# Attention layer with layer norms and one selected feed-forward expert

A Trainium2 kernel in raw Bass for eight cores, and a series of changes to it. Each change is traced through the code, then its result is given.

Each of eight cores handles alternate query rows of one batch element and walks four query blocks of eight head pairs, with projections, output and feed-forward work filled in between the score and value matmuls. `make_order` builds one fixed list of work for each engine by sorting items on estimated times, or on step numbers for TensorE, and each engine then runs its list in program order. TensorE does matmuls and lead transposes, VectorE statistics, evictions and normalisation, ScalarE exponentials, roots and evictions, Pool weight loads, diagonal masks and bias splitting, and the sync queue most DMAs. Projection units alternate between the two banks of `pj`, and a unit waits for the eviction of the unit two before it. Every cross-engine order, and each order between Pool's own cores, comes from explicit semaphore counts, many of them derived from the sorted lists.

## The inputs

The reference program's inputs, by name, type and shape, before any split over the cores:

~~~text
L0_attn_x: float32 [4, 4096, 1024]
L0_attn_Wq: float32 [1024, 1024]
L0_attn_bq: float32 [1024]
L0_attn_Wk: float32 [1024, 1024]
L0_attn_bk: float32 [1024]
L0_attn_Wv: float32 [1024, 1024]
L0_attn_bv: float32 [1024]
L0_attn_Wp: float32 [1024, 1024]
L0_attn_bp: float32 [1024]
L0_ffn_W: float32 [8, 1024, 1024]
L0_ffn_b: float32 [8, 1024]
L0_ffn_logits: float32 [8]
L0_ffn_u: float32 [8]
~~~

## The kernel

This version passes the check below. Parts that the changes do not touch are left out, as marked.

~~~python
import numpy as np
import ml_dtypes
import concourse.bass as bass
import concourse.mybir as mybir
from concourse.bass_utils import run_bass_kernel_spmd
from concourse.bass_core_rust import IndirectOffsetOnAxis
F32 = mybir.dt.float32
BF16 = mybir.dt.bfloat16
I32 = mybir.dt.int32
AF = mybir.ActivationFunctionType
ALU = mybir.AluOpType
AX = mybir.AxisListType
B, T, C, H, D = 4, 4096, 1024, 16, 64
KT = 3072
TQ = 2048
NT = 4
EPS = 1e-5
SBUF_LOW = 2176
SBUF_HIGH = 229368
LOG8 = float(np.log(8.0))
BAND = 86
N0 = [0, 84, 170, 256, 340, 426]
DIAG = [[0], [1], [2, 5], [3, 4]]
def host_masks(r):
    m = np.zeros((128, 6, BAND), dtype=np.float32)
    for j in range(6):
        key = 128 * j + np.arange(128)
        pos = 4 * (key // 3) + key % 3
        query = 2 * (N0[j] + np.arange(BAND)) + r
        m[:, j, :] = pos[:, None] <= query[None, :]
    return np.ascontiguousarray(m.reshape(128, 6 * BAND))
def steps_of(t):
    full = [[(c, 0, 512, 0)] for c in range(6 * t)]
    diag = []
    for js in DIAG:
        off, parts = 0, []
        for j in js:
            parts.append((6 * t + j, N0[j], 512 - N0[j], off))
            off += 512 - N0[j]
        diag.append(parts)
    return full + diag
STEPS = []
FIRST, LAST = [], []
for _t in range(NT):
    for _hp in range(8):
        FIRST.append(len(STEPS) // 2)
        STEPS += [(8 * _t + _hp, parts) for parts in steps_of(_t)]
        LAST.append(len(STEPS) // 2 - 1)
NP = len(STEPS) // 2
BASE = [FIRST[8 * t] for t in range(NT)]
COUNT = [LAST[8 * t + 7] + 1 - FIRST[8 * t] for t in range(NT)]
TAIL = [12, 13, 14, 15]
def masked(s):
    k, parts = STEPS[s]
    return parts[0][0] >= 6 * (k // 8)
def unit_us(u):
    return {"K": 1.32, "Q": 1.73, "V": 1.73, "N": 0.4, "C": 0.2, "O": 1.73, "F": 1.73}[u[0]]
def proj_units(n):
    q = [("Q", n, e) for e in range(8)]
    k0, k1 = [[("K", g, e) for e in range(8)] for g in (2 * n, 2 * n + 1)]
    v0, v1 = [[("V", g, sc, eh) for sc in range(3) for eh in range(2)] for g in (2 * n, 2 * n + 1)]
    k0 = k0[:3] + [("N", "Q", n, 0)] + k0[3:6] + [("N", "Q", n, 1)] + k0[6:]
    v0 = v0[:3] + [("N", "K", 2 * n, 0)] + v0[3:5] + [("N", "K", 2 * n, 1)] + v0[5:]
    v1 = v1[:2] + [("N", "K", 2 * n + 1, 0)] + v1[2:4] + [("N", "K", 2 * n + 1, 1)] + v1[4:] + [("C", n)]
    return q + k0 + v0 + k1 + v1
def lead_units():
    t = [("T", i) for i in range(10)]
    k0, k1 = [[("K", g, e) for e in range(8)] for g in (0, 1)]
    q = [("Q", 0, e) for e in range(8)]
    v = [("V", g, sc, eh) for g in (0, 1) for sc in range(3) for eh in range(2)]
    out = t[:3] + k0[:2] + t[3:4] + k0[2:4] + t[4:5] + k0[4:6] + t[5:6] + k0[6:]
    out += k1[:1] + t[6:7] + k1[1:3] + t[7:8] + k1[3:4] + [("N", "K", 0, 0)] + k1[4:5] + t[8:9] + k1[5:7] + t[9:]
    out += k1[7:] + [("N", "K", 0, 1)] + q[:4] + [("N", "K", 1, 0)] + q[4:] + [("N", "K", 1, 1)]
    out += v[:2] + [("N", "Q", 0, 0)] + v[2:5] + [("N", "Q", 0, 1)] + v[5:8] + [("C", 0)] + v[8:]
    return out
def post_units():
    o = [[("O", s, eh) for eh in range(2)] for s in range(16)]
    f = [[("F", s, eh) for eh in range(2)] for s in range(16)]
    mid = o[0] + o[1]
    for s in range(2, 12):
        mid += o[s] + f[s - 2]
    mid += f[10] + f[11]
    return mid
def spread(units, first, count):
    total = sum(unit_us(u) for u in units)
    out, done = {}, 0.0
    for u in units:
        n = 8 if u[0] in "KQVOF" else 1
        for c in range(n):
            here = out.setdefault(first + int(count * done / total), [])
            if here and here[-1][0] == u:
                here[-1] = (u, here[-1][1], c + 1)
            else:
                here.append((u, c, c + 1))
            done += unit_us(u) / n
    return out
def whole(u):
    return (u, 0, 8 if u[0] in "KQVOF" else 1)
def step_us(s):
    return sum(w for _, _, w, _ in STEPS[s][1]) / 512
def clock(fills):
    begin, end, now = [], {}, 0.0
    for m in range(NP):
        begin.append(now)
        wide = step_us(2 * m) + step_us(2 * m + 1)
        pe = 0.2 + 0.22 * wide
        for u, c0, c1 in fills.get(m, []):
            pe += unit_us(u) * (c1 - c0) / whole(u)[2]
            end[u] = now + pe
        pe += 0.1 + 0.44 * wide
        now += max(pe, 0.2 + 1.07 * wide)
    begin.append(now)
    return begin, end
def token_tiles():
    def kv(g):
        return [("kv", 384 * g + 128 * i, g % 2, 128 * i) for i in range(3)]
    def qt(n):
        return [("q", 512 * n + 128 * i, 2, 128 * i) for i in range(4)]
    out = kv(0) + kv(1) + qt(0)
    for n in range(1, 4):
        out += qt(n) + kv(2 * n) + kv(2 * n + 1)
    return out
TILES = token_tiles()
Q_TILE = [6, 10, 20, 30]
KV_TILE = [0, 3, 14, 17, 24, 27, 34, 37]
def make_order():
    ln = {i: 5.0 + 2.7 * i for i in range(10)}
    lead, end, now = lead_units(), {}, 0.0
    for u in lead:
        if u[0] == "T":
            now = max(now, ln[u[1]] + 4.3)
        now += 0.8 if u[0] == "T" else unit_us(u)
        end[u] = now
    lead_us = now + 1.0
    ln = {i: x - lead_us for i, x in ln.items()}
    end = {u: x - lead_us for u, x in end.items()}
    fills = {}
    for t in range(3):
        fills.update(spread(proj_units(t + 1), BASE[t], COUNT[t] * 0.94))
    fills.update(spread(post_units(), BASE[3] + 1, COUNT[3] * 0.98))
    begin, fill_end = clock(fills)
    end.update(fill_end)
    start = [begin[BASE[t]] for t in range(NT)] + [begin[NP]]
    ln.update({10 + i: end["Q", 0, 7] - 2.0 + 4.0 * i for i in range(4)})
    ln.update({14 + i: end["V", 1, 1, 1] + 4.0 * i for i in range(6)})
    for t in (0, 1):
        q_free, kv_free = end["Q", t + 1, 7], end["V", 2 * t + 2, 2, 1]
        ln.update({Q_TILE[t + 2] + i: max(q_free - 4.0, ln[Q_TILE[t + 2] - 1] + 4.0) + 4.2 * i for i in range(4)})
        ln.update({KV_TILE[2 * t + 4] + i: max(kv_free - 4.0, ln[KV_TILE[2 * t + 4] - 1] + 4.0) + 4.2 * i for i in range(3)})
        ln.update({KV_TILE[2 * t + 5] + i: start[t + 1] - 2.0 + 5.0 * i for i in range(3)})
    pe, dve, act, pool, sp = [], [], [], [], []
    for i, u in enumerate(lead):
        if u[0] == "T":
            pe.append((-200.0 + i, "turnin", u[1]))
        else:
            pe.append((-200.0 + i, "unit", whole(u)))
    for m in range(NP):
        pe.append((m, "qk", m))
        for i, u in enumerate(fills.get(m, [])):
            pe.append((m + 0.1 + 0.01 * i, "unit", u))
        pe.append((m + 1.5, "pv", m))
    for i, s in enumerate(TAIL):
        pe.append((NP + 2.0 + 0.1 * i, "tailo", s))
        pe.append((NP + 3.0 + 0.1 * i, "tailf", s))
    squared = z_free = f_free = -200.0
    for u, x in end.items():
        if u[0] == "T":
            act.append((x + 0.1, "feature", u[1]))
        elif u[0] in "KQ":
            by_act = (u[1] // 2 if u[0] == "K" else u[1]) < 3
            (act if by_act else dve).append((x + 0.1, "evict", u))
        elif u[0] == "V":
            dve.append((x + 0.1, "evict", u))
        elif u[0] == "N":
            e4 = end[u[1], u[2], 4 * u[3] + 3]
            dve.append((max(e4 + 1.0, squared + 0.4), "square", u))
            squared = x
            dve.append((x + 0.1, "norm", u))
            if u[1:] in (("K", 3, 1), ("K", 5, 1), ("K", 7, 1), ("Q", 0, 1)):
                dve.append((x + 0.6, "bound", u[2] // 2))
        elif u[0] == "C":
            dve.append((x + 0.1, "cmax", u[1]))
            act.append((x + 0.6, "croot", u[1]))
            dve.append((x + 1.4, "negc", u[1]))
        elif u[0] == "O":
            x = max(x, z_free)
            dve.append((x + 0.2, "zadd", u[1:]))
            if u[2] == 1:
                z_free = x + 1.2 + 5.6
                dve.append((x + 1.2, "zstat", u[1]))
                act.append((x + 1.2 + 4.0, "zroot", u[1]))
                dve.append((x + 1.2 + 5.5, "x1", u[1]))
                act.append((x + 1.2 + 10.0, "x1root", u[1]))
                dve.append((x + 1.2 + 11.5, "ln3", u[1]))
                sp.append((x + 1.2 + 12.5, "turn", u[1]))
        elif u[0] == "F":
            x = max(x, f_free)
            dve.append((x + 0.2, "fadd", u[1:]))
            if u[2] == 1:
                f_free = x + 1.2 + 6.1
                dve.append((x + 1.2, "fstat", u[1]))
                act.append((x + 1.2 + 4.0, "froot", u[1]))
                dve.append((x + 1.2 + 6.0, "final", u[1]))
                sp.append((x + 1.2 + 9.0, "store", u[1]))
                if u[1] + 4 < 16:
                    sp.append((x + 1.2 + 12.0, "resid", u[1] + 4))
    for s in range(4):
        sp.append((start[3] - 1.0 + 0.01 * s, "resid", s))
    for i in range(40):
        x = ln[i]
        dve.append((x, "stats", i))
        if i < 10:
            act.append((x + 2.0, "rstd", i))
            dve.append((x + 3.3, "apply", i))
        else:
            act.append((x + 2.4, "rstd", i))
            dve.append((x + 4.3, "apply", i))
            sp.append((x + 5.3, "feature", i))
            if i + 3 < 40:
                sp.append((x + 5.4, "token", i + 3))
    sp.append((-400.0, "consts", 0))
    for i in range(10):
        sp.append((-399.0 + i, "token", i))
    sp.append((-393.5, "consts", 1))
    for i in range(3):
        sp.append((-250.0 + i, "token", 10 + i))
    dve.append((-400.0, "fixed", 0))
    act.append((-400.0, "warm", 0))
    act.append((ln[9] + 3.0, "gumbel", 0))
    dve.append((ln[9] + 12.0, "select", 0))
    dve.append((ln[39] + 4.4, "ones", 0))
    for m in range(NP):
        for a in range(2):
            x = begin[m] + 0.4 + 1.1 * a
            act.append((x, "exp", 2 * m + a))
            if masked(2 * m + a):
                pool.append((x + 1.1, "mask", 2 * m + a))
    for k in range(32):
        x = begin[LAST[k] + 2] if LAST[k] + 2 <= NP else begin[NP] + 1.0
        dve.append((x, "ycopy", k))
        by = sp if k < 31 else act
        by.append((x + 1.4, "zrow", k))
        dve.append((x + 4.2, "zinv", k))
        by.append((x + 4.6, "zout", k))
        by.append((x + 7.6, "zback", k))
        dve.append((x + 13.5, "ynorm", k))
    at = begin[NP] + 16.0
    z_at, x_at, f_at, last_at = [0.0, 1.4, 5.2, 9.0], [2.8, 6.6, 10.4, 12.8], [15.2, 18.6, 22.0, 26.0], [17.4, 21.0, 24.5, 28.3]
    for j, s in enumerate(TAIL):
        dve.append((at + z_at[j], "tailz", s))
        act.append((at + z_at[j] + 1.4, "tailzroot", s))
        dve.append((at + x_at[j], "tailx", s))
        act.append((at + x_at[j] + 2.4, "tailln", s))
        sp.append((at + x_at[j] + 4.5, "turn", s))
        dve.append((at + f_at[j], "tailfs", s))
        act.append((at + f_at[j] + 1.4, "tailfroot", s))
        dve.append((at + last_at[j], "taillast", s))
        act.append((at + last_at[j] + 0.6, "tailout", s))
        sp.append((at + last_at[j] + 1.2, "tailstore", s))
    for i in range(3):
        pool.append((begin[FIRST[30]] + 1.0 + 9.0 * i, "biasrow", i))
    pool.append((-400.0, "weights", 0))
    pool.append((end["Q", 3, 7] + 0.5, "wp", 0))
    pool.append((end["K", 7, 7] + 0.5, "wf", 0))
    pool.append((end["V", 7, 2, 1] + 0.5, "bf", 0))
    sp.append((end["V", 7, 2, 1] + 0.5, "biases", 0))
    return [sorted(q, key=lambda item: item[0]) for q in (pe, dve, act, pool, sp)]
PE_Q, DVE_Q, ACT_Q, POOL_Q, SP_Q = make_order()
def numbers(queue, *kinds):
    out = {}
    for _, kind, key in queue:
        if kind in kinds:
            out[key] = len(out) + 1
    return out
UNITS = [part[0] for _, kind, part in PE_Q if kind == "unit" and part[1] == 0]
UNIT_N = {u: i + 1 for i, u in enumerate(UNITS)}
EVD_N = numbers(DVE_Q, "evict")
EVA_N = numbers(ACT_Q, "evict")
SQ_N = numbers(DVE_Q, "square")
SQUARES = list(SQ_N)
NORM_N = numbers(DVE_Q, "norm")
MASK_N = numbers(POOL_Q, "mask")
ZADD_N = numbers(DVE_Q, "zadd")
FADD_N = numbers(DVE_Q, "fadd")
BROWS = 16
def build_nc():
    nc = bass.Bass("TRN2", target_bir_lowering=False, dynamic_dma_scratch_size=2048)
    xq_d = nc.dram_tensor("xq", [TQ, C], F32, kind="ExternalInput").ap()
    xkv_d = nc.dram_tensor("xkv", [KT, C], F32, kind="ExternalInput").ap()
    wq_d = nc.dram_tensor("wq", [C, C], F32, kind="ExternalInput").ap()
    wk_d = nc.dram_tensor("wk", [C, C], F32, kind="ExternalInput").ap()
    wv_d = nc.dram_tensor("wv", [C, C], F32, kind="ExternalInput").ap()
    wp_d = nc.dram_tensor("wp", [C, C], F32, kind="ExternalInput").ap()
    bq_d = nc.dram_tensor("bq", [128, 8], F32, kind="ExternalInput").ap()
    bk_d = nc.dram_tensor("bk", [128, 8], F32, kind="ExternalInput").ap()
    bv_d = nc.dram_tensor("bv", [1, C], F32, kind="ExternalInput").ap()
    bp_d = nc.dram_tensor("bp", [1, C], F32, kind="ExternalInput").ap()
    wf_d = nc.dram_tensor("wf", [8 * C, C], F32, kind="ExternalInput").ap()
    bf_d = nc.dram_tensor("bf", [8, C], F32, kind="ExternalInput").ap()
    lu_d = nc.dram_tensor("lu", [1, 16], F32, kind="ExternalInput").ap()
    mk_d = nc.dram_tensor("mk", [128, 6 * BAND], F32, kind="ExternalInput").ap()
    out_d = nc.dram_tensor("out", [TQ, C], F32, kind="ExternalOutput").ap()
    zscr_d = nc.dram_tensor("zscr", [32, C], F32, kind="Internal").ap()
    part = np.arange(128)
    sel_c = np.zeros((128, 32), dtype=ml_dtypes.bfloat16)
    sel_c[0:64, 0:16] = 1.0
    sel_c[64:128, 16:32] = 1.0
    cbf_c = nc.inline_tensor(
        np.concatenate([sel_c, np.full((128, 128), 1.0 / 16.0, dtype=ml_dtypes.bfloat16),
                        np.eye(128, dtype=ml_dtypes.bfloat16)], axis=1), name="c_bf").ap()
    cf = np.zeros((128, 24), dtype=np.float32)
# ... lines 312 to 318 left out
    def sb(name, shape, dt):
        size = int(np.prod(shape[1:])) * (2 if dt == BF16 else 4)
        place[name] = top[0]
        top[0] += (size + 31) // 32 * 32
        assert top[0] <= SBUF_HIGH
        return nc.alloc_sbuf_tensor_at(name, shape, dt, offset=place[name])
    def over(name, shape, dt, home, skip=0):
        return nc.alloc_sbuf_tensor_at(name, shape, dt, offset=place[home] + skip)
    Ksb = sb("Ksb", [128, 8, 8, 384], BF16)
    Vsb = sb("Vsb", [128, 24, 1040], BF16)
    QY = sb("QY", [128, NT, 8, 512], BF16)
# ... lines 330 to 383 left out
    sps = [nc.alloc_psum_tensor(f"sps{i}", [128, 2, 512], F32) for i in range(2)]
    yab = nc.alloc_psum_tensor("yab", [128, 1024], F32)
    pjs = nc.alloc_psum_tensor("pj", [128, 2, 512], F32)
    pj = [pjs[:, i, :] for i in range(2)]
    tail_ps = [pjs[:], sps[0][:], sps[1][:], yab[:].rearrange("p (a f) -> p a f", a=2)]
    def sem(name):
        return nc.alloc_semaphore(name=name)
# ... lines 391 to 452 left out
    s_done = sem("s_done")
    s_brow = sem("s_brow")
    s_ot = sem("s_ot")
    s_ft = sem("s_ft")
# ... lines 457 to 473 left out
    def evicted(u):
        if u[0] in "KQV":
            return (s_eva, EVA_N[u]) if u in EVA_N else (s_evd, EVD_N[u])
        if u[0] == "N":
            return s_norm, NORM_N[u]
        if u[0] == "C":
            return s_cmax, u[1] + 1
        return (s_zadd, ZADD_N[u[1:]]) if u[0] == "O" else (s_fadd, FADD_N[u[1:]])
    def fm_view(i):
        _, _, slot, col = TILES[i]
        return fm[slot][:, :, col:col + 128]
    def x_of(i):
        return xs_lead[i] if i < 10 else xs_in[i % 3]
    def turn_bank(i):
        return sps[i % 2][:, (i // 2) % 2, :].bitcast(BF16).rearrange("p (c f) -> p c f", c=8)
    def tensor_engine():
        PE = nc.tensor
        def wait_tiles(first, count):
            if first < 10:
                PE.wait_ge(s_feat, first + count)
            else:
                for i in (first + count - 2, first + count - 1):
                    PE.wait_ge(s_fm[i % 2], 16 * (i // 2 - 4))
        def turnin(i):
            PE.wait_ge(s_apply, i + 1)
            if i >= 4:
                PE.wait_ge(s_feat, i - 3)
            for c in range(8):
                mm = PE.transpose(turn_bank(i)[:, c, :], tok[i % 2][:, 128 * c:128 * c + 128], cbf[:, 160:288])
            mm.then_inc(s_turnin, 1)
        def unit(part):
            u, c0, c1 = part
            n = UNIT_N[u]
            ps = pj[n % 2]
            if n > 2 and c0 == 0:
                free_sem, free_n = evicted(UNITS[n - 3])
                PE.wait_ge(free_sem, free_n)
            if u[0] == "K":
# ... lines 512 to 528 left out
            elif u[0] == "V":
                _, g, sc, eh = u
                for c in range(c0, c1):
                    if (g, sc, eh) == (0, 0, 0) and c % 4 == 0:
                        PE.wait_ge(s_w["wv", c // 4], 16)
                    mm = PE.matmul(ps[:], fm[g % 2][:, c, 128 * sc:128 * sc + 128],
                                   wvb[:, c, 512 * eh:512 * eh + 512], start=(c == 0), stop=(c == 7))
            elif u[0] == "N":
# ... lines 537 to 580 left out
        def qk_ready(t):
            for u in (("K", 2 * t, 7), ("K", 2 * t + 1, 7), ("Q", t, 7)):
                ev_sem, ev_n = evicted(u)
                PE.wait_ge(ev_sem, ev_n)
        def pv(m):
# ... lines 586 to 594 left out
            for s in (2 * m, 2 * m + 1):
# ... lines 596 to 600 left out
                for c, n0, w, off in parts:
                    first = s == 2 * FIRST[k]
                    final = s == 2 * LAST[k] + 1 and off + w == 428
                    for hd in range(2):
                        h = 2 * hp + hd
# ... lines 606 to 609 left out
        def tail_begin(s, eh):
            bank = tail_ps[s - 12][:, eh, :]
            PE.matmul(bank, bsel[:], brow[0][:, 512 * eh:512 * eh + 512], start=True, stop=False)
            for c in range(7):
                PE.matmul(bank, QY[:, 3, c, 128 * (s - 12):128 * (s - 11)],
                          wpb[:, c, 512 * eh:512 * eh + 512], start=False, stop=False)
        def tail_end(s, eh):
            PE.matmul(tail_ps[s - 12][:, eh, :], QY[:, 3, 7, 128 * (s - 12):128 * (s - 11)],
                      wpb[:, 7, 512 * eh:512 * eh + 512], start=False, stop=True).then_inc(s_ot, 1)
        def tail_o(s):
            if s == 12:
                PE.wait_ge(s_brow, BROWS)
                PE.wait_ge(s_ynorm, 62)
                for u in UNITS[-2:]:
                    ev_sem, ev_n = evicted(u)
                    PE.wait_ge(ev_sem, ev_n)
            if s == 13:
                PE.wait_ge(s_exp, 2 * NP - 1)
            if s == 14:
                PE.wait_ge(s_exp, 2 * NP)
            if s == 15:
                PE.wait_ge(s_ycopy, 32)
# ... lines 632 to 642 left out
        def tail_f(s):
            PE.wait_ge(s_turn[s % 2], 16 * (s // 2 + 1))
            for eh in range(2):
                bank = tail_ps[s - 12][:, eh, :]
                PE.matmul(bank, bsel[:], brow[1][:, 512 * eh:512 * eh + 512], start=True, stop=False)
                for c in range(8):
                    mm = PE.matmul(bank, ln3T[s % 2][:, c, :], wfb[:, c, 512 * eh:512 * eh + 512],
                                   start=False, stop=(c == 7))
                mm.then_inc(s_ft, 1)
# ... lines 652 to 665 left out
    def vector_engine():
        V = nc.vector
# ... lines 668 to 677 left out
        def apply(i):
            st = lnst[:, i % 2, :]
            V.wait_ge(s_rstd, i + 1)
            if i >= 12:
                V.wait_ge(s_fm[i % 2], 16 * (i // 2 - 5))
            elif i >= 2:
                V.wait_ge(s_turnin, i - 1)
            V.tensor_scalar(out=tok[i % 2][:], in0=x_of(i)[:], scalar1=st[:, 12:13], scalar2=st[:, 15:16],
                            op0=ALU.subtract, op1=ALU.mult).then_inc(s_apply, 1)
        def evict(u):
            ps = pj[UNIT_N[u] % 2]
            V.wait_ge(s_unit, UNIT_N[u])
            if u[0] == "V":
                _, g, sc, eh = u
                if u == ("V", 0, 0, 0):
                    V.wait_ge(s_bv, 16)
                dst = Vsb[:, 3 * g + sc, :].rearrange("p (h c) -> p h c", c=65)[:, 8 * eh:8 * eh + 8, 0:64]
                V.tensor_tensor(out=dst, in0=ps[:].rearrange("p (h c) -> p h c", c=64),
                                in1=bvb[:, 512 * eh:512 * eh + 512].rearrange("p (h c) -> p h c", c=64),
# ... lines 697 to 705 left out
        def square(u):
# ... lines 707 to 709 left out
            if SQ_N[u] > 1:
                V.wait_ge(s_unit, UNIT_N[SQUARES[SQ_N[u] - 2]])
            if what == "K":
                src = Ksb[:, n, 4 * half:4 * half + 4, :].rearrange("p e f -> p (e f)")
# ... lines 714 to 717 left out
        def norm(u):
            _, what, n, half = u
            ps = pj[UNIT_N[u] % 2]
            V.wait_ge(s_unit, UNIT_N[u])
            if what == "K":
                V.reduce_max(out=nkm[:, half, n:n + 1], in_=ps[:, 0:384], axis=AX.X).then_inc(s_norm, 1)
            else:
                V.reduce_max(out=nqm[:, half:half + 1], in_=ps[:], axis=AX.X).then_inc(s_norm, 1)
        def bound(n):
            V.wait_ge(s_norm, max(NORM_N["N", "K", 2 * n + 1, 1], NORM_N["N", "Q", n, 1]))
            V.reduce_max(out=dgt[:, 0:2], in_=nkm[:, :, 0:2 * n + 2], axis=AX.X).then_inc(s_bnd, 1)
            V.wait_ge(s_bnd, 4 * n + 1)
# ... lines 730 to 734 left out
        def cmax(n):
            V.wait_ge(s_unit, UNIT_N["C", n])
            V.tensor_scalar(out=cc[:], in0=pj[UNIT_N["C", n] % 2][:, 0:8], scalar1=1e-12, scalar2=None,
                            op0=ALU.max).then_inc(s_cmax, 1)
        def negate(n):
            V.wait_ge(s_croot, n + 1)
            V.tensor_scalar(out=negc[:, 8 * n:8 * n + 8], in0=cc[:], scalar1=0.5, scalar2=-1.0,
                            op0=ALU.add, op1=ALU.mult).then_inc(s_negc, 1)
# ... lines 743 to 762 left out
        def ycopy(k):
            V.wait_ge(s_pv, LAST[k] + 1)
            if k >= 2:
                V.wait_ge(s_ynorm, 2 * k - 2)
            V.tensor_copy(out=yev[k % 2][:], in_=yab[0:65, :]).then_inc(s_ycopy, 1)
        def zinv(k):
            V.wait_ge(s_zrow[k % 2], 16 * (k // 2 + 1))
            V.reciprocal(out=zi[:, k % 2, :], in_=zr[:, k % 2, :]).then_inc(s_zinv, 1)
        def ynorm(k):
            t, hp = k // 8, k % 8
            V.wait_ge(s_zback, 16 * (k + 1))
            V.tensor_tensor(out=QY[0:64, t, hp, :], in0=yev[k % 2][0:64, 0:512], in1=zb[:, 0:512],
                            op=ALU.mult).then_inc(s_ynorm, 1)
            V.tensor_tensor(out=QY[64:128, t, hp, :], in0=yev[k % 2][0:64, 512:1024], in1=zb[:, 512:1024],
                            op=ALU.mult).then_inc(s_ynorm, 1)
        def zadd(key):
            s, eh = key
            u = ("O", s, eh)
            if u == ("O", 0, 0):
                V.wait_ge(s_bp, 16)
            V.wait_ge(s_unit, UNIT_N[u])
            if s > 0:
                V.wait_ge(s_x1, 2 * s - 1)
                V.wait_ge(s_zbn, 2 * s - 1 + eh)
            V.tensor_tensor(out=zf[:, 512 * eh:512 * eh + 512], in0=pj[UNIT_N[u] % 2][:],
                            in1=bpb[:, 512 * eh:512 * eh + 512], op=ALU.add).then_inc(s_zadd, 1)
        def zstat(s):
            st = zst[:, s % 2, :]
            for eh in range(2):
                V.wait_ge(s_zadd, ZADD_N[s, eh])
                V.bn_stats(out=st[:, 6 * eh:6 * eh + 6], in_=zf[:, 512 * eh:512 * eh + 512]).then_inc(s_zbn, 1)
            V.wait_ge(s_zbn, 2 * s + 2)
            V.bn_aggr(out=st[:, 12:14], in_=st[:, 0:12]).then_inc(s_zstat, 1)
# ... lines 796 to 807 left out
        def layer3(s):
            xt = xst[:, s % 2, :]
            V.wait_ge(s_xroot, s + 1)
            if s > 0:
                V.wait_ge(s_turn[(s - 1) % 2], 16 * ((s - 1) // 2 + 1))
            V.tensor_scalar(out=ln3[:], in0=xr[s % 4][:], scalar1=xt[:, 12:13], scalar2=xt[:, 15:16],
                            op0=ALU.subtract, op1=ALU.mult).then_inc(s_ln3, 1)
        def fadd(key):
            s, eh = key
            u = ("F", s, eh)
            if u == ("F", 0, 0):
                V.wait_ge(s_bf, 16)
            V.wait_ge(s_unit, UNIT_N[u])
            if s > 0:
                V.wait_ge(s_fin, 2 * s - 1)
            V.tensor_tensor(out=ff[:, 512 * eh:512 * eh + 512], in0=pj[UNIT_N[u] % 2][:],
                            in1=bfb[:, 512 * eh:512 * eh + 512], op=ALU.add).then_inc(s_fadd, 1)
        def fstat(s):
            st = fst[:, s % 2, :]
            for eh in range(2):
                V.wait_ge(s_fadd, FADD_N[s, eh])
                V.bn_stats(out=st[:, 6 * eh:6 * eh + 6], in_=ff[:, 512 * eh:512 * eh + 512]).then_inc(s_fbn, 1)
            V.wait_ge(s_fbn, 2 * s + 2)
            V.bn_aggr(out=st[:, 12:14], in_=st[:, 0:12]).then_inc(s_fstat, 1)
# ... lines 832 to 841 left out
        def tail_z(s):
            j = s - 12
            for eh in range(2):
                V.wait_ge(s_ot, 2 * j + eh + 1)
                V.bn_stats(out=tst[:, j, 6 * eh:6 * eh + 6], in_=tail_ps[j][:, eh, :]).then_inc(s_tzbn, 1)
            V.wait_ge(s_tzbn, 2 * j + 2)
            V.bn_aggr(out=tst[:, j, 12:14], in_=tst[:, j, 0:12]).then_inc(s_tzst, 1)
# ... lines 849 to 864 left out
        def tail_fs(s):
            j = s - 12
            for eh in range(2):
                V.wait_ge(s_ft, 2 * j + eh + 1)
                V.bn_stats(out=tst[:, j, 32 + 6 * eh:38 + 6 * eh], in_=tail_ps[j][:, eh, :]).then_inc(s_tfbn, 1)
            V.wait_ge(s_tfbn, 2 * j + 2)
            V.bn_aggr(out=tst[:, j, 44:46], in_=tst[:, j, 32:44]).then_inc(s_tfst, 1)
        def tail_last(s):
            j, x = s - 12, xr[s % 4]
            V.wait_ge(s_tfroot, 3 * j + 1)
            for eh in range(2):
                half = x[:, 512 * eh:512 * eh + 512]
                V.scalar_tensor_tensor(out=half, in0=tail_ps[j][:, eh, :], scalar=tst[:, j, 47:48], in1=half,
                                       op0=ALU.mult, op1=ALU.add).then_inc(s_tfin, 1)
        for _, kind, key in DVE_Q:
            if kind == "fixed":
                V.memset(cst[:, 0:1], EPS).then_inc(s_fixed, 1)
                V.memset(cst[:, 1:2], -LOG8).then_inc(s_fixed, 1)
                V.memset(Vsb[:, 0:18, :].rearrange("p t (h c) -> p (t h) c", c=65)[:, :, 64:65],
                         1.0).then_inc(s_fixed, 1)
            elif kind == "ones":
                V.wait_ge(s_apply, 40)
                V.memset(Vsb[:, 18:24, :].rearrange("p t (h c) -> p (t h) c", c=65)[:, :, 64:65],
# ... lines 888 to 907 left out
            elif kind == "ycopy":
                ycopy(key)
            elif kind == "zinv":
                zinv(key)
            elif kind == "ynorm":
                ynorm(key)
            elif kind == "zadd":
                zadd(key)
# ... lines 916 to 935 left out
    def scalar_engine():
        A = nc.scalar
        def rstd(i):
            st = lnst[:, i % 2, :]
            A.wait_ge(s_stat, i + 1)
            A.activation(out=st[:, 14:15], in_=st[:, 13:14], func=AF.Ln, bias=cst[:, 0:1],
                         scale=1.0).then_inc(s_logv, 1)
            A.wait_ge(s_logv, i + 1)
            A.activation(out=st[:, 15:16], in_=st[:, 14:15], func=AF.Exp, scale=-0.5).then_inc(s_rstd, 1)
        def feature(i):
            A.wait_ge(s_turnin, i + 1)
            A.activation(out=fm_view(i), in_=turn_bank(i), func=AF.Copy).then_inc(s_feat, 1)
        def zroot(s):
            st = zst[:, s % 2, :]
            A.wait_ge(s_zstat, s + 1)
            A.activation(out=st[:, 14:15], in_=st[:, 13:14], func=AF.Ln, bias=cst[:, 0:1],
                         scale=1.0).then_inc(s_zlog, 1)
            A.wait_ge(s_zlog, s + 1)
            A.activation(out=st[:, 15:16], in_=st[:, 14:15], func=AF.Exp, scale=-0.5).then_inc(s_zroot, 1)
        def x1root(s):
            st = xst[:, s % 2, :]
            A.wait_ge(s_xstat, s + 1)
            A.activation(out=st[:, 14:15], in_=st[:, 13:14], func=AF.Ln, bias=cst[:, 0:1],
                         scale=1.0).then_inc(s_xlog, 1)
            A.wait_ge(s_xlog, s + 1)
            A.activation(out=st[:, 15:16], in_=st[:, 14:15], func=AF.Exp, scale=-0.5).then_inc(s_xroot, 1)
        def froot(s):
            st = fst[:, s % 2, :]
            A.wait_ge(s_fstat, s + 1)
            A.activation(out=st[:, 14:15], in_=st[:, 13:14], func=AF.Ln, bias=cst[:, 0:1],
                         scale=1.0).then_inc(s_flog, 1)
            A.wait_ge(s_flog, s + 1)
            A.activation(out=st[:, 15:16], in_=st[:, 14:15], func=AF.Exp, scale=-0.5).then_inc(s_froot, 1)
        def evict(u):
            ps = pj[UNIT_N[u] % 2]
            if u == ("K", 0, 0):
                A.wait_ge(s_const, 48)
            A.wait_ge(s_unit, UNIT_N[u])
            if u[0] == "K":
                _, g, e = u
# ... lines 976 to 981 left out
        def croot(n):
            A.wait_ge(s_cmax, n + 1)
            A.activation(out=cc[:], in_=cc[:], func=AF.Ln).then_inc(s_clog, 1)
            A.wait_ge(s_clog, n + 1)
            A.activation(out=cc[:], in_=cc[:], func=AF.Exp, scale=0.5, bias=cst[:, 1:2]).then_inc(s_croot, 1)
# ... lines 987 to 996 left out
        def tail_zroot(s):
            st = tst[:, s - 12, :]
            A.wait_ge(s_tzst, s - 11)
            A.activation(out=st[:, 14:15], in_=st[:, 13:14], func=AF.Ln, bias=cst[:, 0:1],
                         scale=1.0).then_inc(s_tzlog, 1)
            A.wait_ge(s_tzlog, s - 11)
            A.activation(out=st[:, 15:16], in_=st[:, 14:15], func=AF.Exp, scale=-0.5).then_inc(s_tzroot, 1)
# ... lines 1004 to 1032 left out
        def tail_out(s):
            j, x = s - 12, xr[s % 4]
            A.wait_ge(s_tfroot, 3 * j + 3)
            for eh in range(2):
                half = x[:, 512 * eh:512 * eh + 512]
                A.wait_ge(s_tfin, 2 * j + eh + 1)
                A.activation(out=half, in_=half, func=AF.Identity, bias=tst[:, j, 52:53],
                             scale=1.0).then_inc(s_tdone, 1)
        for _, kind, key in ACT_Q:
# ... lines 1042 to 1066 left out
            elif kind == "zrow":
                A.wait_ge(s_ycopy, key + 1)
                A.dma_start(out=zr[:, key % 2, :], in_=yev[key % 2][64:65, :]).then_inc(s_zrow[key % 2], 16)
            elif kind == "zout":
                A.wait_ge(s_zinv, key + 1)
                A.dma_start(out=zscr_d[key].rearrange("(p f) -> p f", p=128),
                            in_=zi[:, key % 2, :]).then_inc(s_zout, 16)
            elif kind == "zback":
                A.wait_ge(s_zout, 16 * (key + 1))
                A.wait_ge(s_ynorm, 2 * key)
                A.dma_start(out=zb[:], in_=zscr_d[key].partition_broadcast(64)).then_inc(s_zback, 16)
            elif kind == "tailzroot":
                tail_zroot(key)
            elif kind == "tailln":
                tail_ln(key)
            elif kind == "tailfroot":
                tail_froot(key)
            else:
                tail_out(key)
    def pool_engine():
        G = nc.gpsimd
        def load(name, dst, src, h):
            G.dma_start(out=dst[:, :, 512 * h:512 * h + 512],
                        in_=src[:, 512 * h:512 * h + 512].rearrange("(c p) f -> p c f", p=128)
                        ).then_inc(s_w[name, h], 16)
        def mask(s):
            k, parts = STEPS[s]
            G.wait_ge(s_exp, s + 1)
            for i, (c, _, _, off) in enumerate(parts):
                j = c - 6 * (k // 8)
                view = Pr[:, s % 4, :, off:off + BAND]
                op = G.tensor_tensor(out=view, in0=view, in1=mk[:, j:j + 1, :].broadcast_to([128, 2, BAND]),
                                     op=ALU.mult)
            op.then_inc(s_mask, 1)
        def load_rows(name, dst, src, h):
            G.dma_start(out=dst[:, 4 * h:4 * h + 4, :],
                        in_=src[512 * h:512 * h + 512, :].rearrange("(c p) f -> p c f", p=128)
                        ).then_inc(s_w[name, h], 16)
        def bias_row(i):
            n, b, row, rest = 6 * i, (bpb, bfb)[i], brow[i], brest[i]
            G.wait_ge((s_bp, s_bf)[i], 16)
            if i == 0:
                G.wait_ge(s_unit, UNIT_N["O", 7, 1])
            else:
                G.wait_ge(s_brow, 6)
            G.tensor_copy(out=row[:], in_=b[:]).then_inc(s_brow, 1)
            G.wait_ge(s_brow, n + 1)
            G.tensor_tensor(out=rest[:], in0=b[:], in1=row[:], op=ALU.subtract).then_inc(s_brow, 1)
            G.wait_ge(s_brow, n + 2)
            G.tensor_copy(out=row[32:64, :], in_=rest[32:64, :]).then_inc(s_brow, 1)
            G.wait_ge(s_brow, n + 3)
            G.tensor_copy(out=row[64:128, :], in_=rest[64:128, :]).then_inc(s_brow, 1)
            G.wait_ge(s_brow, n + 4)
            G.tensor_tensor(out=rest[64:128, :], in0=rest[64:128, :], in1=row[64:128, :],
                            op=ALU.subtract).then_inc(s_brow, 1)
            G.wait_ge(s_brow, n + 5)
            G.tensor_copy(out=row[64:128, :], in_=rest[64:128, :]).then_inc(s_brow, 1)
            G.wait_ge(s_brow, n + 6)
        def bias_select():
            G.wait_ge(s_brow, 12)
            G.memset(bsel[:], 0.0).then_inc(s_brow, 1)
            for i, p in enumerate((0, 32, 64)):
                G.wait_ge(s_brow, 13 + i)
                G.memset(bsel[p:p + 1, :], 1.0).then_inc(s_brow, 1)
            G.wait_ge(s_brow, BROWS)
        for _, kind, key in POOL_Q:
            if kind == "weights":
                load("wk", wkb, wk_d, 0)
                load("wk", wkb, wk_d, 1)
                G.wait_ge(s_w["wk", 1], 16)
                load_rows("wq", wqb, wq_d, 0)
                load_rows("wq", wqb, wq_d, 1)
                G.wait_ge(s_w["wq", 0], 16)
                load_rows("wv", wvb, wv_d, 0)
                load_rows("wv", wvb, wv_d, 1)
                G.dma_start(out=mk[:].rearrange("p j f -> p (j f)"), in_=mk_d).then_inc(s_mk, 16)
                G.wait_ge(s_mk, 16)
            elif kind == "mask":
                mask(key)
            elif kind == "biasrow":
                if key < 2:
                    bias_row(key)
                else:
                    bias_select()
            elif kind == "wp":
                G.wait_ge(s_unit, UNIT_N["Q", 3, 7])
                load_rows("wp", wpb, wp_d, 0)
                load_rows("wp", wpb, wp_d, 1)
            elif kind == "wf":
                G.wait_ge(s_sel, 8)
                G.wait_ge(s_unit, UNIT_N["K", 7, 7])
                for c in range(8):
                    G.indirect_dma_start(out=wfb[:, c, :], out_offset=None, in_=wf_d,
                                         in_offset=IndirectOffsetOnAxis(gcol[:, c:c + 1], 0)
                                         ).then_inc(s_wf[c], 16)
            else:
                G.wait_ge(s_unit, UNIT_N["V", 7, 2, 1])
                G.indirect_dma_start(out=bfb[:], out_offset=None, in_=bf_d,
                                     in_offset=IndirectOffsetOnAxis(gidx[:, 0:1], 0)).then_inc(s_bf, 16)
    def sync_engine():
        S = nc.sync
        def token(i):
            what, row, _, _ = TILES[i]
            src = xkv_d if what == "kv" else xq_d
# ... lines 1171 to 1181 left out
        def feature(i):
            what, row, slot, _ = TILES[i]
            S.wait_ge(s_apply, i + 1)
            if what == "q" and row >= 512:
                S.wait_ge(s_unit, UNIT_N["Q", row // 512 - 1, 7])
            if what == "kv" and row >= 768:
                S.wait_ge(s_unit, UNIT_N["V", row // 384 - 2, 2, 1])
            S.dma_start(out=fm_view(i), in_=tok[i % 2][:], transpose=True).then_inc(s_fm[i % 2], 16)
        for _, kind, key in SP_Q:
            if kind == "token":
                token(key)
            elif kind == "consts" and key == 0:
                S.dma_start(out=cbf[:], in_=cbf_c).then_inc(s_cbf, 16)
            elif kind == "consts":
                S.dma_start(out=lub[:], in_=lu_d[0].partition_broadcast(128)).then_inc(s_lu, 16)
                S.dma_start(out=cfs[:], in_=cf_c).then_inc(s_const, 16)
# ... lines 1198 to 1202 left out
            elif kind == "zrow":
                S.wait_ge(s_ycopy, key + 1)
                S.dma_start(out=zr[:, key % 2, :], in_=yev[key % 2][64:65, :]).then_inc(s_zrow[key % 2], 16)
            elif kind == "zout":
                S.wait_ge(s_zinv, key + 1)
                S.dma_start(out=zscr_d[key].rearrange("(p f) -> p f", p=128),
                            in_=zi[:, key % 2, :]).then_inc(s_zout, 16)
            elif kind == "zback":
                S.wait_ge(s_zout, 16 * (key + 1))
                if key > 0:
                    S.wait_ge(s_ynorm, 2 * key)
                S.dma_start(out=zb[:], in_=zscr_d[key].partition_broadcast(64)).then_inc(s_zback, 16)
            elif kind == "biases":
                S.wait_ge(s_unit, UNIT_N["V", 7, 2, 1])
                S.dma_start(out=bpb[:], in_=bp_d[0].partition_broadcast(128)).then_inc(s_bp, 16)
            elif kind == "resid":
                if key == 0:
                    S.wait_ge(s_unit, UNIT_N["V", 7, 2, 1])
                if key >= 4:
                    S.wait_ge(s_out[key % 4], 16 * (key // 4))
                S.dma_start(out=xr[key % 4][:], in_=xq_d[128 * key:128 * key + 128, :]).then_inc(s_res[key % 4], 16)
            elif kind == "turn":
# ... lines 1225 to 1230 left out
                elif key >= 2:
                    S.wait_ge(s_unit, UNIT_N["F", key - 2, 1])
                staged = ln3 if key < 12 else ln3t[key % 2]
                S.dma_start(out=ln3T[key % 2][:], in_=staged[:], transpose=True).then_inc(s_turn[key % 2], 16)
# ... lines 1235 to 1248 left out
    sync_engine()
    return nc
_NC_CACHE = {}
def _get_nc():
    if "nc" not in _NC_CACHE:
        _NC_CACHE["nc"] = build_nc()
    return _NC_CACHE["nc"]
def kernel(L0_attn_x, L0_attn_Wq, L0_attn_bq, L0_attn_Wk, L0_attn_bk,
           L0_attn_Wv, L0_attn_bv, L0_attn_Wp, L0_attn_bp,
# ... lines 1258 to 1291 left out
    for core in range(8):
        b, r = core // 2, core % 2
        out[b, r::2] = res.results[core]["out"]
    return out
~~~

## The check

Each version is built for the chip and then run in the instruction-level simulator with its race detector on. The run must end, and the outputs must be finite and agree with the reference within bounds. A version can fail by a data race (a PSUM bank conflict among them), a semaphore race, a deadlock, NaN or inf, wrong values, a read of memory that it has not written, or a refusal by the build. The simulator fills memory that was never written with NaN and refuses most reads of bytes that still belong to an earlier tile.

## Change 1, to the kernel above

~~~diff
--- before.py
+++ after.py
@@ -1121,14 +1121,12 @@
                             op=ALU.subtract).then_inc(s_brow, 1)
             G.wait_ge(s_brow, n + 5)
             G.tensor_copy(out=row[64:128, :], in_=rest[64:128, :]).then_inc(s_brow, 1)
-            G.wait_ge(s_brow, n + 6)
         def bias_select():
             G.wait_ge(s_brow, 12)
             G.memset(bsel[:], 0.0).then_inc(s_brow, 1)
             for i, p in enumerate((0, 32, 64)):
                 G.wait_ge(s_brow, 13 + i)
                 G.memset(bsel[p:p + 1, :], 1.0).then_inc(s_brow, 1)
-            G.wait_ge(s_brow, BROWS)
         for _, kind, key in POOL_Q:
             if kind == "weights":
                 load("wk", wkb, wk_d, 0)
~~~

The change removes the wait for s_brow at n + 6 that ends bias_row and the wait at BROWS that ends bias_select. Two things are to be checked: whether the second bias_row and bias_select still wait for all earlier s_brow increments before their own, and whether tail_o holds tail_begin until the last writes to brow and bsel have finished.

The second `bias_row` call still has `G.wait_ge(s_brow, 6)` and `bias_select` still opens with `G.wait_ge(s_brow, 12)`, the exact totals of one and two calls. The three items sit 1.0, 10.0 and 19.0 after `begin[FIRST[30]]`, and head pair 30 has nine unmasked pairs of at least 2.34 each first, so no mask falls between them. On TensorE, 6 + 6 + 4 = 16 increments match `PE.wait_ge(s_brow, BROWS)`. Both places hold.

The last `G.memset(bsel[p:p + 1, :], 1.0)` has p = 64, and no Pool wait on `s_brow` now follows it. The next Pool item is `mask`, whose `G.wait_ge(s_exp, s + 1)` orders it behind ScalarE's `exp` but not behind that memset. Its multiply writes all 128 partitions of `Pr`. Cores take partitions counted from an instruction's first one, as the waits between the memsets of `bsel` suggest: the memset at 64 is core 0's work, while partitions 64 to 79 of the multiply are core 4's.

The Trainium skill's GPSIMD page states that a core starts its next share without waiting for the others. Two cores can write within the same 16 partitions at once, which is a hazard though the buffers differ.

Verdict: it fails with a data race.

Result: the version failed with a data race.

~~~text
RaceCondition: Serialization hazard (Pool instruction with Q7 core 0 writing SBUF partitions 64-79 then Pool instruction with Q7 core 4 writing SBUF partitions 64-79): the earlier instruction is Pool instruction #218 and engine Pool is only synchronized with Pool instructions through #217 when the current instruction issues; two Q7 cores both reading, or both writing, the same 16 SBUF partitions at the same time can corrupt data and hang the Pool engine (seen on trn2 hardware). Make the Pool engine wait for the earlier instruction's completion before it issues the current one.
Earlier instruction:
I-8833 :  PL Memset out=[dt.bfloat16@bsel_109_set+8192:[[128, 1], [1, 128]]] mode=Const constant=16256  update:S[s_brow]++1
Current instruction:
[cut]
~~~

## Change 2, to the kernel above

~~~diff
--- before.py
+++ after.py
@@ -217,18 +217,18 @@
             dve.append((x + 4.3, "apply", i))
             sp.append((x + 5.3, "feature", i))
             if i + 3 < 40:
-                sp.append((x + 5.4, "token", i + 3))
+                sp.append((x + 5.2, "token", i + 3))
     sp.append((-400.0, "consts", 0))
     for i in range(10):
         sp.append((-399.0 + i, "token", i))
-    sp.append((-393.5, "consts", 1))
+    sp.append((-396.5, "consts", 1))
+    sp.append((-393.5, "consts", 2))
     for i in range(3):
         sp.append((-250.0 + i, "token", 10 + i))
     dve.append((-400.0, "fixed", 0))
     act.append((-400.0, "warm", 0))
     act.append((ln[9] + 3.0, "gumbel", 0))
     dve.append((ln[9] + 12.0, "select", 0))
-    dve.append((ln[39] + 4.4, "ones", 0))
     for m in range(NP):
         for a in range(2):
             x = begin[m] + 0.4 + 1.1 * a
@@ -238,12 +238,13 @@
     for k in range(32):
         x = begin[LAST[k] + 2] if LAST[k] + 2 <= NP else begin[NP] + 1.0
         dve.append((x, "ycopy", k))
-        by = sp if k < 31 else act
+        by, late = (sp, 1.35) if k < 31 else (act, 1.0)
         by.append((x + 1.4, "zrow", k))
-        dve.append((x + 4.2, "zinv", k))
-        by.append((x + 4.6, "zout", k))
-        by.append((x + 7.6, "zback", k))
-        dve.append((x + 13.5, "ynorm", k))
+        dve.append((x + 4.2 * late, "zinv", k))
+        by.append((x + 4.6 * late, "zout", k))
+        by.append((x + 7.6 * late, "zback", k))
+        again = begin[LAST[k + 2] + 2] - 0.3 if k < 29 else begin[NP] + 20.0
+        dve.append((min(x + 13.5 * late, again), "ynorm", k))
     at = begin[NP] + 16.0
     z_at, x_at, f_at, last_at = [0.0, 1.4, 5.2, 9.0], [2.8, 6.6, 10.4, 12.8], [15.2, 18.6, 22.0, 26.0], [17.4, 21.0, 24.5, 28.3]
     for j, s in enumerate(TAIL):
@@ -274,6 +275,17 @@
     return out
 UNITS = [part[0] for _, kind, part in PE_Q if kind == "unit" and part[1] == 0]
 UNIT_N = {u: i + 1 for i, u in enumerate(UNITS)}
+LEAD = len(lead_units()) - 10
+def bank_number(u):
+    return (UNIT_N[u] - 1) % (4 if UNIT_N[u] <= LEAD else 2)
+def banks_before():
+    last, out = {}, {}
+    for u in UNITS:
+        if bank_number(u) in last:
+            out[u] = last[bank_number(u)]
+        last[bank_number(u)] = u
+    return out
+BEFORE = banks_before()
 EVD_N = numbers(DVE_Q, "evict")
 EVA_N = numbers(ACT_Q, "evict")
 SQ_N = numbers(DVE_Q, "square")
~~~

The change retimes the token, zinv, zout, zback and ynorm items, adds a third consts item, drops the ones item, and defines bank_number and BEFORE. Two things are to be checked: whether column 64 of every head in Vsb[:, 18:24, :] is written before pv reads it, and whether sync_engine's transfers for each consts key leave s_lu and s_const at the counts their waiters expect.

The `fixed` item sets column 64 of each head in `Vsb[:, 0:18, :]`, and the V evictions write only columns `0:64` of each 65. The memset for `Vsb[:, 18:24, :]` stands under `kind == "ones"`, and the diff drops the only item of that kind, while the diagonal steps of block 3 use key tiles 18 to 23. That is a fault, but those steps come late in the run.

`SP_Q` now holds `consts` with keys 0, 1 and 2. `sync_engine` tests `kind == "consts" and key == 0` and then a plain `elif kind == "consts":`, so keys 1 and 2 both take the second branch. Each visit opens with the DMA into `lub[:]`, adding 16 to `s_lu`, with no wait before it in the branch; only tokens 3 to 5 sit between the visits.

The Trainium skill's DMA page states that two DMAs on one queue are ordered only by a wait on the first's completion semaphore. The two writes of `lub` are unordered, and 16 on `s_lu` can mix increments of both. `s_const` is doubled likewise. This comes at the start of SP's work, so it is met first.

Verdict: it fails with a data race.

Result: the version failed with a data race.

~~~text
RaceCondition: Single-core race (core 0)
WRITE(lub_77) without proper synchronization with prior op WRITE(lub_77) that updates s_lu to 16, but this WRITE only waited on s_lu >= 0. Both are SDMA packets (numbered per (queue, engine) ring, over the whole run, in the order their producers registered them): prior is packets on HWDGE queue of SP (qSPDynamicHW) engines 0,1,2,3,4,5,6,7,8,9,10,11,12,13,14,15 (#4 on engine 0); current is packets on HWDGE queue of SP (qSPDynamicHW) engines 0,1,2,3,4,5,6,7,8,9,10,11,12,13,14,15 (#12 on engine 0): same ring (engine 0), but no packet from #4 up to (not including) #12 carries DMB or WB, and a bit  [cut]
[cut]
~~~

## Change 3, to the kernel above

~~~diff
--- before.py
+++ after.py
@@ -1121,7 +1121,6 @@
                             op=ALU.subtract).then_inc(s_brow, 1)
             G.wait_ge(s_brow, n + 5)
             G.tensor_copy(out=row[64:128, :], in_=rest[64:128, :]).then_inc(s_brow, 1)
-            G.wait_ge(s_brow, n + 6)
         def bias_select():
             G.wait_ge(s_brow, 12)
             G.memset(bsel[:], 0.0).then_inc(s_brow, 1)
~~~

The change removes the wait for s_brow at n + 6 that ends each bias_row call. Two things are to be checked: whether whatever Pool runs next, mask included, is independent of the last copy into row[64:128, :], and whether the waits at 6 in the second bias_row and at 12 in bias_select keep the s_brow counts exact.

The three `biasrow` items are keyed 1.0, 10.0 and 19.0 after `begin[FIRST[30]]`. Head pair 29's last mask is keyed 2.6 after the start of its last pair, which `clock` makes at least 0.2 + 1.07 * 1.67 = 1.99 long, so it sorts before 1.0. Head pair 30 has 18 unmasked steps, nine pairs of at least 2.34, so its first mask lies past 22.5. The three items therefore run back to back. Behind the last copy of the first call, Pool meets `G.wait_ge((s_bp, s_bf)[i], 16)` and `G.wait_ge(s_brow, 6)` before it issues anything; behind that of the second call it meets `G.wait_ge(s_brow, 12)`.

Each call adds six increments, so 6 and 12 each include the copy into `row[64:128, :]`. `bias_select` adds 1 and then 3, its waits run 12, 13, 14, 15, and its closing `G.wait_ge(s_brow, BROWS)` at 16 is kept. The next mask is issued only after that. `PE.wait_ge(s_brow, BROWS)` in `tail_o` counts the same 16.

Verdict: it passes the check.

Result: the version passed the check.
